# A change to a kernel

A Trainium2 kernel in Tile. Each change is traced through the code before it is run; then its result is given, and at the end why.

## The inputs

The reference program's inputs, by name, type and shape:

~~~text
L0_attn_a_x: float32 [4, 1024, 256]
L0_attn_a_W_dq: float32 [128, 256]
L0_attn_a_W_uq: float32 [256, 128]
L0_attn_a_W_dkv: float32 [128, 256]
L0_attn_a_W_uk: float32 [256, 128]
L0_attn_a_W_uv: float32 [256, 128]
L0_attn_a_W_o: float32 [256, 256]
L0_attn_b_conv_w: float32 [256, 4]
L0_attn_b_Wq: float32 [256, 128]
L0_attn_b_Wk: float32 [256, 128]
L0_attn_b_Wv: float32 [256, 256]
L0_attn_b_Wb: float32 [256, 4]
L0_attn_b_Wg: float32 [256, 256]
L0_attn_b_norm_w: float32 [64]
L0_attn_b_Wo: float32 [256, 256]
L0_ffn_wf: float32 [256, 256]
L0_ffn_uf: float32 [256, 256]
L0_ffn_bf: float32 [256]
L0_ffn_wi: float32 [256, 256]
L0_ffn_ui: float32 [256, 256]
L0_ffn_bi: float32 [256]
L0_ffn_wc: float32 [256, 256]
L0_ffn_uc: float32 [256, 256]
L0_ffn_bc: float32 [256]
L0_ffn_wo: float32 [256, 256]
L0_ffn_uo: float32 [256, 256]
L0_ffn_bo: float32 [256]
L0_ffn_in_c: float32 [256]
~~~

## The kernel

This version passes the check below. Parts that the changes do not touch are left out, as marked.

~~~python
import math
from contextlib import ExitStack
import concourse.bass as bass
import concourse.tile as tile
from concourse import mybir
from concourse.bass import ds
from concourse.masks import make_identity
from concourse._compat import with_exitstack
F32 = mybir.dt.float32
BF16 = mybir.dt.bfloat16
AF = mybir.ActivationFunctionType
ALU = mybir.AluOpType
AX = mybir.AxisListType
PSUM = bass.MemoryType.PSUM
P = 128
B, T, C = 4, 1024, 256
KC = C // P
TT = 32
NTL = T // TT
EPS = 1e-5
NEG = -1e30
NH, HS = 16, 16
QL = KVL = 128
H, DK, DV = 4, 32, 64
class Ctx:
    pass
def attention(k, w, x):
    nc, tc = k.nc, k.tc
    NT = T // P
    NG = NH // 4
    NU = B * NG
    ROW = HS
    STEPS = [
# ... lines 34 to 37 left out
    with ExitStack() as es:
        wp = es.enter_context(tc.tile_pool(name="a_w", bufs=1))
        big = es.enter_context(tc.tile_pool(name="a_big", bufs=1))
        sm = es.enter_context(tc.tile_pool(name="a_sm", bufs=2))
        dr = es.enter_context(tc.tile_pool(name="a_dram", bufs=2, space=bass.MemoryType.DRAM))
        pys = es.enter_context(tc.tile_pool(name="a_psy", bufs=1, space=PSUM))
        pss = es.enter_context(tc.tile_pool(name="a_pss", bufs=7, space=PSUM))
        batches = [Ctx() for _ in range(B)]
        units = [Ctx() for _ in range(NU)]
        for i, u in enumerate(units):
            u.b, u.g = divmod(i, NG)
        def load(b):
            bt = batches[b]
            bt.xa = big.tile([P, NT, C], F32, tag="xa", name="xa", bufs=3)
            for q in range(2):
                nc.sync.dma_start(
                    out=bt.xa[:, ds(4 * q, 4), :],
                    in_=x[b, ds(q * 512, 512), :].rearrange("(n p) d -> p n d", p=P),
                )
        load(0)
        wdqT = wp.tile([P, KC, QL], F32, name="wdqT")
        wdkvT = wp.tile([P, KC, KVL], F32, name="wdkvT")
        nc.scalar.dma_start(out=wdkvT, in_=w["W_dkvT"].rearrange("(k p) m -> p k m", p=P))
        nc.scalar.dma_start(out=wdqT, in_=w["W_dqT"].rearrange("(k p) m -> p k m", p=P))
        wq = wp.tile([P, C], F32, name="wq")
        wk = wp.tile([P, C], F32, name="wk")
        ve = wp.tile([P, C], F32, name="ve")
        mask = wp.tile([P, 512], F32, name="mask")
# ... lines 66 to 70 left out
        identb = wp.tile([P, P], BF16, name="identb")
        nc.vector.tensor_copy(identb, k.ident)
        mb = wp.tile([P, P], BF16, name="mb")
        nc.gpsimd.memset(mb, 0.0)
# ... lines 75 to 78 left out
        kbuf = [wp.tile([P, T], F32, name=f"k{i}") for i in range(3)]
        qbuf = [wp.tile([P, T], F32, name=f"q{i}") for i in range(3)]
        for i, t in enumerate(kbuf + qbuf):
            (nc.vector if i % 2 else nc.gpsimd).memset(t, 0.0)
        vb = [wp.tile([P, NT, NH, 32], F32, name=f"vb{i}") for i in range(2)]
        for t in vb:
            nc.gpsimd.memset(t, 0.0)
            nc.gpsimd.memset(t[:, :, :, ROW : ROW + 1], 1.0)
        prep = sm.tile([P, 4, 512], F32, tag="p", name="prep", bufs=3).rearrange("p j t -> p (j t)")
# ... lines 88 to 93 left out
        neg = sm.tile([P, 4, 512], F32, tag="p", name="neg", bufs=3).rearrange("p j t -> p (j t)")
# ... lines 95 to 103 left out
        ps = pss.tile([P, KC, P], F32, tag="s", name="ps_wq")
        for kc in range(KC):
            nc.tensor.transpose(ps[:, kc, :], wuq[:, kc, :], k.ident)
        nc.scalar.activation(wq, ps.rearrange("p k m -> p (k m)"), AF.Copy, scale=1.0 / math.sqrt(HS))
        ps = pss.tile([P, KVL], F32, tag="s", name="ps_p1")
        for kc in range(KC):
            nc.tensor.matmul(ps, wuq[:, kc, :], wuk[:, kc, :], start=kc == 0, stop=kc == KC - 1)
        nc.vector.tensor_copy(p1, ps)
        ps = pss.tile([P, C], F32, tag="s", name="ps_ke")
        nc.tensor.matmul(ps, p1, wdq, start=True, stop=True)
        nc.vector.tensor_copy(wk, ps)
        ps = pss.tile([P, C], F32, tag="s", name="ps_ve")
        for kc in range(KC):
            nc.tensor.matmul(ps, wuv[:, kc, :], woT[:, kc, :], start=kc == 0, stop=kc == KC - 1)
        nc.vector.tensor_copy(ve, ps)
        def stats(b, c):
            bt = batches[b]
            st = sm.tile([P, 2, 6], F32, tag="stats", name="stats")
            mv = sm.tile([P, 2, 2], F32, tag="mv", name="mv")
            rs = sm.tile([P, 2], F32, tag="rs", name="rs")
            for i in range(2):
                nc.vector.bn_stats(st[:, i, :], bt.xa[:, c + i, :])
                nc.vector.bn_aggr(mv[:, i, :], st[:, i, :])
            nc.gpsimd.tensor_scalar(rs, mv[:, :, 1], EPS, None, ALU.add)
            nc.gpsimd.tensor_tensor(rs, rs, k.mhalf[:, 0:2], ALU.pow)
            bt.xn = []
            for i in range(2):
                xn = sm.tile([P, C], F32, tag="xn", name="xn")
                nc.gpsimd.tensor_scalar(
                    xn, bt.xa[:, c + i, :], mv[:, i, 0:1], rs[:, i : i + 1], ALU.subtract, ALU.mult
                )
                bt.xn.append(xn)
        def turn(b, c, after=False):
            bt = batches[b]
            if c == 0 and not after:
                bt.xnT = big.tile([P, KC, NT, P], F32, tag="xnT", name="xnT")
            ps = pss.tile([P, KC, 2, P], F32, tag="s", name="ps_ln")
            for i in range(2):
                for kc in range(KC):
                    nc.tensor.transpose(ps[:, kc, i, :], bt.xn[i][:, ds(kc * P, P)], k.ident)
            if after:
                nc.scalar.copy(
                    k.xnT[:, :, b, ds(c * P, 2 * P)], ps.rearrange("p k n t -> p k (n t)")
                )
            else:
                nc.scalar.copy(bt.xnT[:, :, ds(c, 2), :], ps)
        def latent(b, n, name, wt):
            bt = batches[b]
            if n == 0:
                setattr(bt, name, big.tile([P, T], F32, tag=name, name=name))
            ps = pss.tile([P, 512], F32, tag="s", name="ps_lat")
            for kc in range(KC):
                nc.tensor.matmul(
                    ps, wt[:, kc, :], bt.xnT[:, kc, ds(4 * n, 4), :].rearrange("p n t -> p (n t)"),
                    start=kc == 0, stop=kc == KC - 1,
                )
            nc.scalar.copy(getattr(bt, name)[:, ds(n * 512, 512)], ps)
        def vals(b, j):
            bt = batches[b]
            ps = pss.tile([P, 2, C], F32, tag="s", name="ps_v")
            for i in range(2):
                nc.tensor.matmul(ps[:, i, :], bt.ckv[:, ds((j + i) * P, P)], ve, start=True, stop=True)
            nc.scalar.copy(
                vb[b % 2][:, ds(j, 2), :, 0:HS], ps.rearrange("p n (h d) -> p n h d", d=HS)
            )
        def feature(b, mc, n, name, wt, src):
            bt = batches[b]
            if mc == n == 0:
                setattr(bt, name, big.tile([P, KC, T], F32, tag=name, name=name))
            ps = pss.tile([P, 512], F32, tag="s", name="ps_f")
            nc.tensor.matmul(
                ps, wt[:, ds(mc * P, P)], getattr(bt, src)[:, ds(n * 512, 512)], start=True, stop=True
            )
            nc.scalar.copy(getattr(bt, name)[:, mc, ds(n * 512, 512)], ps)
        def heads(i):
            u = units[i]
            bt = batches[u.b]
            u.k, u.q = kbuf[i % 3], qbuf[i % 3]
            if i >= 3:
                nc.sync.dma_start(out=u.q[ds(ROW, 4, step=32), :], in_=u.q[ds(ROW + 1, 4, step=32), :])
            for dst, src in ((u.k, bt.kall), (u.q, bt.qall)):
                for j in range(4):
                    nc.sync.dma_start(
                        out=dst[ds(32 * j, HS), :],
                        in_=src[ds(64 * (u.g % 2) + HS * j, HS), u.g // 2, :],
                    )
        def of_batch(b):
            out = []
            for n in range(2):
                for c in (4 * n, 4 * n + 2):
                    out.append(lambda c=c: stats(b, c))
                    out.append(lambda c=c: turn(b, c))
            for n in range(2):
                out.append(lambda n=n: latent(b, n, "ckv", wdkvT))
                out.append(lambda n=n: latent(b, n, "qd", wdqT))
            for mc in range(KC):
                for n in range(2):
                    out.append(lambda mc=mc, n=n: feature(b, mc, n, "kall", wk, "ckv"))
                    out.append(lambda mc=mc, n=n: feature(b, mc, n, "qall", wq, "qd"))
            for j in range(0, NT, 2):
                out.append(lambda j=j: vals(b, j))
            return out
        def first_cells(g):
            f = k.f
            ps = pss.tile([P, KC], F32, tag="s", name="ps_z0")
            for m in range(KC):
                for kc in range(KC):
                    nc.tensor.matmul(
                        ps[:, m : m + 1], f["u" + g][:, kc, ds(m * P, P)], f["in_c"][:, kc : kc + 1],
                        start=kc == 0, stop=kc == KC - 1,
                    )
            nc.vector.tensor_tensor(f["z" + g], ps, f["b" + g], ALU.add)
        def rows(j):
            return ds(32 * j, 32)
        def quad(i, s):
            first = units[i + 1] if i + 1 < NU else None
            second = units[i] if i >= 0 else None
            qt, c0, n, half, kt = STEPS[s]
            if second is not None:
                p = sm.tile([P, 4, 512], F32, tag="p", name="p", bufs=3)
                second.p[s] = p
                q0 = 512 - n
            if first is not None and s == 0:
                first.m = sm.tile([P, 2, 4, 4], F32, tag="m", name="m")
                first.m0 = sm.tile([P, 4, 4], F32, tag="m0", name="m0")
            kinds = []
            if first is None or second is None:
                kinds.append([(first is not None, j) for j in range(4)])
            else:
                kinds += [[(False, 2), (True, 0), (False, 3), (True, 1)]]
                kinds += [[(False, 0), (True, 2), (False, 1), (True, 3)]]
            def make(kind):
                tiles = []
                diag = kt >= 4 * half
                for one, j in kind:
                    ps = pss.tile([P, 512], F32, tag="s", name="ps_s1" if one else "ps_s2")
                    tiles.append(ps)
                    if diag and not one:
                        nc.tensor.matmul(ps[:, :P], identb, mb, start=True, stop=True)
                for (one, j), ps in zip(kind, tiles):
                    if one:
                        nc.tensor.matmul(
                            ps[:, :n], first.q[rows(j), ds(qt * P, P)], first.k[rows(j), ds(c0, n)],
                            start=True, stop=True,
                        )
                    else:
                        nc.tensor.matmul(
                            ps[:, :n], second.k[rows(j), ds(kt * P, P)],
                            second.q[rows(j), ds(half * 512 + q0, n)], start=not diag, stop=True,
                            skip_group_check=diag,
                        )
                for (one, j), ps in zip(kind, tiles):
                    if not one:
                        nc.scalar.activation(p[:, j, q0:], ps[:, :n], AF.Exp)
                        continue
                    if c0 + n == (qt + 1) * P:
                        junk = sm.tile([P, 512], BF16, tag="junk", name="junk")
                        nc.vector.tensor_tensor_reduce(
                            out=junk[:, :n], in0=ps[:, :n], in1=mask[:, 512 - n :], scale=1.0,
                            scalar=-3e38 if qt < 4 else first.m0[:, j, qt - 4 : qt - 3],
                            op0=ALU.add, op1=ALU.max, accum_out=first.m[:, qt // 4, j, qt % 4 : qt % 4 + 1],
                        )
                    else:
                        nc.vector.tensor_reduce(
                            first.m0[:, j, qt - 4 : qt - 3], ps[:, :n], AX.X, ALU.max
                        )
            make(kinds[0])
# ... lines 271 to 274 left out
        def greatest(i, half):
            u = units[i]
            ps = pss.tile([16, P], F32, tag="s", name="ps_m")
            nc.tensor.transpose(ps, u.m[:, half].rearrange("p j q -> p (j q)"), k.ident)
            mT = sm.tile([16, P], F32, tag="mT", name="mT")
            nc.scalar.copy(mT, ps)
            d = dr.tile([16, P], F32, tag="md", name="md")
            nc.sync.dma_start(out=d, in_=mT)
            nc.sync.dma_start(
                out=u.q[ds(ROW, 4, step=32), ds(half * 512, 512)],
                in_=d.rearrange("(j q) t -> j (q t)", j=4),
            )
        def values(i, s):
# ... lines 288 to 291 left out
            if kt == 0:
                u.y = pys.tile([P, 512], F32, tag="y", name="ps_y")
# ... lines 294 to 298 left out
            if last:
                u.ys = sm.tile([P, 512], F32, tag="ys", name="ys")
                nc.scalar.copy(u.ys, u.y)
        def weighed(i, half):
            u = units[i]
            xa = batches[u.b].xa
            pt = pss.tile([P, 4, 4, 32], F32, tag="s", name="ps_yT")
            for n in range(4):
                nc.tensor.transpose(
                    pt[:, n].rearrange("p j r -> p (j r)"), u.ys[:, ds(n * P, P)], k.ident
                )
            rec = sm.tile([P, 4, 4], F32, tag="rec", name="rec")
            nc.vector.reciprocal(rec, pt[:, :, :, ROW])
            yt = sm.tile([P, 4, 4, HS], F32, tag="yt", name="yt")
# ... lines 313 to 316 left out
            nc.gpsimd.tensor_tensor(xs, xs, yt.rearrange("p n j d -> p n (j d)"), ALU.add)
            if u.g == NG - 1:
                nc.sync.dma_start(
                    out=k.x1[u.b, ds(512 * half, 512), :].rearrange("(n p) d -> p n d", p=P),
                    in_=xa[:, ds(4 * half, 4), :],
                )
        LAG = 2
        with tc.manual_schedule():
# ... lines 325 to 327 left out
            for b in range(1, 3):
                load(b)
            heads(0)
            heads(1)
            rest = now[16:]
            for i in range(-1, NU):
                if i >= 0 and i % NG == 0 and i // NG + 1 < B:
                    rest += of_batch(i // NG + 1)
                if i > NG and i % NG == 1:
                    for c in range(0, NT, 2):
                        rest.append(lambda b=i // NG - 1, c=c: stats(b, c))
                        rest.append(lambda b=i // NG - 1, c=c: turn(b, c, True))
                if i == NG + 1:
                    rest += [lambda g=g: first_cells(g) for g in "fic"]
                left = NG - 1 - i % NG if i >= 0 else 1
                share = -(-len(rest) // left) if left > 0 else len(rest)
                places = [[] for _ in range(24)]
                for a, f in enumerate(rest[:share]):
                    places[2 + a * 21 // max(share, 1)].append(f)
                rest = rest[share:]
                if i + 1 < NU:
                    places[10].append(lambda i=i: greatest(i + 1, 0))
                if 0 <= i < NU - 2:
                    places[18 if i % NG == 2 else 4].append(lambda i=i: heads(i + 2))
                if i >= 0:
                    units[i].p = {}
                    places[0].insert(0, lambda i=i: greatest(i, 1))
                    places[13].insert(0, lambda i=i: weighed(i, 0))
                if i >= 1:
                    places[5].insert(0, lambda i=i: weighed(i - 1, 1))
                for s in range(12):
                    run = quad(i, s)
                    next(run)
                    for f in places[2 * s]:
                        f()
                    at = i * 12 + s - LAG
                    if at >= 0:
                        values(*divmod(at, 12))
# ... lines 366 to 368 left out
                if i == 1:
                    k.load_ffn()
                if i == NG + 2:
                    load(B - 1)
            for at in range(NU * 12 - LAG, NU * 12):
                values(*divmod(at, 12))
            weighed(NU - 1, 1)
def feed_and_delta(k, w, out):
    nc, tc, f = k.nc, k.tc, k.f
    GT = 8
    SUB = 7
    LAG = GT + SUB + 3
    W = TT + 1
    with ExitStack() as es:
        wp = es.enter_context(tc.tile_pool(name="d_w", bufs=1))
        hp = es.enter_context(tc.tile_pool(name="d_h", bufs=6))
        big = es.enter_context(tc.tile_pool(name="d_big", bufs=1))
        sm = es.enter_context(tc.tile_pool(name="d_sm", bufs=1))
        kp = es.enter_context(tc.tile_pool(name="d_keep", bufs=LAG))
        io = es.enter_context(tc.tile_pool(name="d_io", bufs=2))
        dr = es.enter_context(tc.tile_pool(name="d_dram", bufs=2, space=bass.MemoryType.DRAM))
        pps = es.enter_context(tc.tile_pool(name="d_ps", bufs=2, space=PSUM))
        pzu = es.enter_context(tc.tile_pool(name="d_psz", bufs=1, space=PSUM))
        poo = es.enter_context(tc.tile_pool(name="d_pso", bufs=1, space=PSUM))
        pq = es.enter_context(tc.tile_pool(name="d_ps4", bufs=1, space=PSUM))
        wa = wp.tile([P, KC, 2 * P + H], F32, name="wa")
        wv = wp.tile([P, KC, C], F32, name="wv")
        wg = wp.tile([P, KC, C], F32, name="wg")
        wo = wp.tile([P, KC, C], F32, name="wo")
        cw = wp.tile([P, KC, 4], F32, name="cw")
        normw = wp.tile([P, 1], F32, name="normw")
# ... lines 400 to 407 left out
        half = wp.tile([P, H], F32, name="half")
        nc.gpsimd.memset(half, 0.5)
        mp = wp.tile([P, B, TT], F32, name="mp")
# ... lines 411 to 419 left out
        inv = [wp.tile([P, H, P], F32, name=f"inv{i}") for i in range(3)]
        for t in inv:
            nc.gpsimd.memset(t, 0.0)
        sbd = wp.tile([P, B, C], F32, name="sbd")
        nc.gpsimd.memset(sbd, 0.0)
        hist = wp.tile([P, KC, B, 3], F32, name="hist")
        nc.gpsimd.memset(hist, 0.0)
        BT = 4
        BL = BT * TT
        blocks = [Ctx() for _ in range(NTL // BT)]
        tiles = [Ctx() for _ in range(NTL)]
        groups = [Ctx() for _ in range(NTL // GT)]
        def enter(n):
            bl = blocks[n]
            bl.x = io.tile([P, BT, C], F32, tag="xb", name="xb", bufs=1)
            for b in range(B):
                nc.sync.dma_start(
                    out=bl.x[ds(b * TT, TT)],
                    in_=k.x2[b, ds(n * BL, BL), :].rearrange("(c t) d -> t c d", t=TT),
                )
        def stats(o, i):
            st = sm.tile([P, 2, 6], F32, tag="stats", name="stats")
            o.mv = sm.tile([P, 2, 2], F32, tag="mv", name="mv", bufs=2)
            for j in range(2):
                nc.vector.bn_stats(st[:, j, :], o.x[:, 2 * i + j, :])
                nc.vector.bn_aggr(o.mv[:, j, :], st[:, j, :])
        def spread(o):
            rs = o.rs = sm.tile([P, 2, 2], F32, tag="rs", name="rs")
            nc.gpsimd.tensor_scalar(rs[:, :, 0], o.mv[:, :, 1], EPS, None, ALU.add)
            nc.gpsimd.tensor_tensor(rs[:, :, 0], rs[:, :, 0], k.mhalf[:, 0:2], ALU.pow)
            nc.gpsimd.tensor_tensor(rs[:, :, 1], o.mv[:, :, 0], rs[:, :, 0], ALU.mult)
            nc.gpsimd.tensor_scalar(rs[:, :, 1], rs[:, :, 1], -1.0, None, ALU.mult)
        def norm(o, i):
            o.xn = []
            for j in range(2):
                xn = sm.tile([P, C], F32, tag="xn", name="xn", bufs=2)
                nc.scalar.activation(
                    xn, o.x[:, 2 * i + j, :], AF.Identity, bias=o.rs[:, j, 1:2], scale=o.rs[:, j, 0:1]
                )
                o.xn.append(xn)
        def padded(n):
            bl = blocks[n]
            bl.xp = big.tile([P, KC, B, 3 + BL], F32, tag="xp", name="xp")
            nc.gpsimd.tensor_copy(bl.xp[:, :, :, 0:3], hist)
        def norm_T(n, i):
            bl = blocks[n]
            ps = pps.tile([P, KC, B, 2, TT], F32, tag="ps1", name="ps_ln")
            for j in range(2):
                for kc in range(KC):
                    nc.tensor.transpose(ps[:, kc, :, j, :], bl.xn[j][:, ds(kc * P, P)], k.ident)
            nc.scalar.copy(
                bl.xp[:, :, :, ds(3 + 2 * i * TT, 2 * TT)], ps.rearrange("p k b c t -> p k b (c t)")
            )
            if i == 1:
                nc.gpsimd.tensor_copy(hist, bl.xp[:, :, :, BL:])
        def tap(n, kc):
            bl = blocks[n]
            if kc == 0:
                bl.h = hp.tile([P, KC, BT, B, TT], F32, tag="h", name="h")
            if kc == 0:
                bl.ch = []
            bl.ch.append(sm.tile([P, B, BL], F32, tag="ch", name="ch", bufs=2))
            nc.scalar.activation(bl.ch[kc], bl.xp[:, kc, :, 0:BL], AF.Copy, scale=cw[:, kc, 0:1])
        def conv(n, kc):
            bl = blocks[n]
            for i in range(1, 4):
                nc.vector.scalar_tensor_tensor(
                    bl.ch[kc], bl.xp[:, kc, :, ds(i, BL)], cw[:, kc, i : i + 1], bl.ch[kc], ALU.mult, ALU.add
                )
        def silu(n, kc):
            bl = blocks[n]
            nc.scalar.activation(
                bl.h[:, kc].rearrange("p c b t -> p b c t"),
                bl.ch[kc].rearrange("p b (c t) -> p b c t", t=TT), AF.Silu,
            )
        def hT(c, kc):
            return blocks[c // BT].h[:, kc, c % BT].rearrange("p b t -> p (b t)")
        def project(dst, c, wt):
            for kc in range(KC):
                nc.tensor.matmul(dst, hT(c, kc), wt[:, kc, :], start=kc == 0, stop=kc == KC - 1)
        def keys(c):
            r = tiles[c]
            pa = pps.tile([P, 2 * P + H], F32, tag="ps1", name="ps_kq")
            project(pa, c, wa)
            r.k = kp.tile([P, P], F32, tag="k", name="k", bufs=LAG + 1)
            r.q = sm.tile([P, P + H], F32, tag="q", name="q", bufs=2)
            nc.scalar.copy(r.k, pa[:, 0:P])
            nc.scalar.copy(r.q, pa[:, P:])
            r.sq = sm.tile([P, 2 * H, DK], F32, tag="sq", name="sq")
            sq = r.sq.rearrange("p h d -> p (h d)")
            nc.scalar.activation(sq[:, 0:P], r.k, AF.Square)
            nc.scalar.activation(sq[:, P:], r.q[:, 0:P], AF.Square)
        def lengths(c):
            r = tiles[c]
            rn = sm.tile([P, 2 * H], F32, tag="rn", name="rn")
# ... lines 515 to 522 left out
            r.nq = kp.tile([P, H], F32, tag="nq", name="nq", bufs=LAG + 1)
            nc.gpsimd.tensor_scalar(r.nq, rn[:, H:], EPS, None, ALU.mult)
        def vals(c):
            r = tiles[c]
            pv = pps.tile([P, C], F32, tag="ps1", name="ps_v")
            project(pv, c, wv)
            r.v = sm.tile([P, C], F32, tag="v", name="v", bufs=2)
            nc.scalar.copy(r.v, pv)
        def turn(c):
            r = tiles[c]
            pt = pps.tile([P, 2, P], F32, tag="ps1", name="ps_T")
            nc.tensor.transpose(pt[:, 0, :], r.k, k.ident)
            nc.tensor.transpose(pt[:, 1, :], r.q[:, 0:P], k.ident)
            r.kv = kp.tile([P, 4 * P], F32, tag="kv", name="kv")
            r.T = r.kv[:, 0 : 2 * P].rearrange("p (a t) -> p a t", a=2)
            nc.scalar.copy(r.T, pt)
        def products(c):
            r, g = tiles[c], groups[c // GT]
            ps = pq.tile([P, H, 512], F32, tag="ps4", name="ps_a")
# ... lines 542 to 544 left out
            if c % GT == 0:
                g.a = dr.tile([GT, B, H, TT, W], F32, tag="ad", name="ad")
            at = sm.tile([P, H, B, W], F32, tag="at", name="at")
# ... lines 548 to 557 left out
        def scores(t):
            r = tiles[t]
            ps = pq.tile([P, H, 512], F32, tag="ps4", name="ps_p")
            for h in range(H):
                rows = ds(DK * h, DK)
                nc.tensor.matmul(ps[:, h, 0:P], r.T[rows, 0, :], r.T[rows, 1, :], start=True, stop=True)
            r.pm = sm.tile([P, H, P], F32, tag="pm", name="pm")
            nc.vector.tensor_tensor(
                r.pm, ps[:, :, 0:P],
                mp.rearrange("p b t -> p (b t)").unsqueeze(1).broadcast_to([P, H, P]), ALU.mult,
            )
        def fetch(g):
            g.m = big.tile([P, TT, W], F32, tag="m", name="m")
            nc.sync.dma_start(out=g.m, in_=g.a.rearrange("c b h j i -> (c b h) j i"))
        def substitution(g):
            m = g.m
            g.c = sm.tile([P, 2, TT], F32, tag="gc", name="gc")
# ... lines 575 to 584 left out
            def finish(c0, n):
                cols = m[:, :, ds(c0, n)]
                nc.gpsimd.tensor_tensor(
                    cols, cols, g.c[:, 0].unsqueeze(2).broadcast_to([P, TT, n]), ALU.mult
                )
                nc.gpsimd.affine_select(
                    out=cols, in_=cols, compare_op=ALU.is_ge, fill=0.0, base=c0,
                    pattern=[[-1, TT], [1, n]], channel_multiplier=0,
                )
                nc.gpsimd.tensor_copy(diag[:, ds(c0, n)], g.c[:, 0, ds(c0, n)])
            for j in range(1, TT - 1):
                n = TT - 1 - j
                t = sm.tile([P, 256], F32, tag="mt", name="mt", bufs=2)
# ... lines 598 to 609 left out
            g.d = dr.tile([GT, B, H, TT, TT], F32, tag="md", name="md")
            nc.sync.dma_start(out=g.d.rearrange("c b h j i -> (c b h) j i"), in_=m[:, :, 0:TT])
            yield 0
        TOTAL = 1400 + sum(2 * j * (TT - 1 - j) + 200 for j in range(1, TT - 1))
        def substitute(s, share):
            g, i = divmod(s - GT - 2, GT)
            if s < GT + 2 or i >= SUB or g >= len(groups):
                return
            g = groups[g]
            if i == 0 and not hasattr(g, "run"):
                g.run, g.done = substitution(g), 0
            want = TOTAL * (i + share) / SUB
            while g.done < want - 100 or (i == SUB - 1 and share == 1):
                n = next(g.run, None)
                if n is None:
                    break
                g.done += n
        def place(c):
            r, g = tiles[c], groups[c // GT]
            r.inv = inv[c % len(inv)]
            for b in range(B):
                nc.sync.dma_start(
                    out=r.inv[ds(b * TT, TT), :, ds(b * TT, TT)],
                    in_=g.d[c % GT, b].rearrange("h j i -> j h i"),
                )
        def from_state(t):
            r = tiles[t]
            r.po = poo.tile([P, C], F32, tag="o", name="ps_o")
            r.z = r.kv[:, 2 * P :]
            if t == 0:
                return
            pz = pzu.tile([P, C], F32, tag="zu", name="ps_z")
            for a, dst in ((0, pz), (1, r.po)):
                for b in range(B):
                    cols = ds(b * TT, TT)
                    nc.tensor.matmul(
                        dst[cols, :], r.T[:, a, cols], sbd[:, b, :], start=True, stop=a == 0,
                        skip_group_check=a == 1,
                    )
                if a == 0:
                    z = sm.tile([P, C], F32, tag="z", name="z")
                    nc.vector.tensor_tensor(z, r.z, pz, ALU.subtract)
                    r.z = z
        def solve(t):
            r = tiles[t]
            pu = pzu.tile([P, C], F32, tag="zu", name="ps_u")
            for h in range(H):
                cols = ds(h * DV, DV)
                nc.tensor.matmul(pu[:, cols], r.inv[:, h, :], r.z[:, cols], start=True, stop=True)
            r.u = sm.tile([P, C], F32, tag="u", name="u")
            nc.scalar.copy(r.u, pu)
        def state(t):
            r = tiles[t]
            if t == NTL - 1:
                return
            pd = pq.tile([P, B, 512], F32, tag="ps4", name="ps_d")
            for b in range(B):
                rows = ds(b * TT, TT)
                nc.tensor.matmul(pd[:, b, 0:C], r.k[rows, :], r.u[rows, :], start=True, stop=True)
            for h in range(H):
                rows, cols = ds(DK * h, DK), ds(DV * h, DV)
# ... lines 671 to 673 left out
        def gate(t):
            r = tiles[t]
            pg = pps.tile([P, C], F32, tag="ps1", name="ps_g")
            project(pg, t, wg)
            r.gs = sm.tile([P, C], F32, tag="gs", name="gs", bufs=2)
            nc.scalar.activation(r.gs, pg, AF.Silu)
        def within(t):
            r = tiles[t]
            for h in range(H):
                cols = ds(h * DV, DV)
                nc.tensor.matmul(
                    r.po[:, cols], r.pm[:, h, :], r.u[:, cols], start=t == 0, stop=True,
                    skip_group_check=True,
                )
            r.osq = sm.tile([P, H, DV], F32, tag="osq", name="osq")
            nc.scalar.activation(r.osq.rearrange("p h d -> p (h d)"), r.po, AF.Square)
        def scale(t):
            r = tiles[t]
            r.og = sm.tile([P, H, DV], F32, tag="og", name="og", bufs=2)
            nc.vector.tensor_tensor(r.og.rearrange("p h d -> p (h d)"), r.po, r.gs, ALU.mult)
            ms = sm.tile([P, H], F32, tag="ms", name="ms")
            nc.vector.tensor_reduce(ms, r.osq, AX.X, ALU.add)
            nc.gpsimd.tensor_scalar(ms, ms, 1.0 / DV, None, ALU.mult)
            nc.gpsimd.tensor_tensor(ms, ms, r.nq, ALU.add)
            nc.gpsimd.tensor_tensor(ms, ms, k.mhalf[:, 0:H], ALU.pow)
            nc.gpsimd.tensor_tensor(r.og, r.og, ms.unsqueeze(2).broadcast_to([P, H, DV]), ALU.mult)
        def turn_out(t):
            r = tiles[t]
            pt = pps.tile([P, KC, P], F32, tag="ps1", name="ps_oT")
            for kc in range(KC):
                nc.tensor.transpose(pt[:, kc, :], r.og[:, ds(2 * kc, 2), :], k.ident)
            r.oT = sm.tile([P, KC, P], F32, tag="oT", name="oT")
            nc.scalar.copy(r.oT, pt)
        def regain(n):
            bl = blocks[n]
            bl.r = io.tile([P, BT, C], F32, tag="xr", name="xr")
            for b in range(B):
                nc.sync.dma_start(
                    out=bl.r[ds(b * TT, TT)],
                    in_=k.x2[b, ds(n * BL, BL), :].rearrange("(c t) d -> t c d", t=TT),
                )
        def result(t):
            r, bl = tiles[t], blocks[t // BT]
            pf = pps.tile([P, C], F32, tag="ps1", name="ps_f")
            for kc in range(KC):
                nc.tensor.matmul(pf, r.oT[:, kc, :], wo[:, kc, :], start=kc == 0, stop=kc == KC - 1)
            y = sm.tile([P, C], F32, tag="f", name="f", bufs=2)
            nc.scalar.copy(y, pf)
            xs = bl.r[:, t % BT, :]
            nc.gpsimd.tensor_tensor(xs, xs, y, ALU.add)
            if t % BT == BT - 1:
                n = t // BT
                for b in range(B):
                    nc.sync.dma_start(
                        out=k.x3[b, ds(n * BL, BL), :].rearrange("(c t) d -> t c d", t=TT),
                        in_=bl.r[ds(b * TT, TT)],
                    )
        banks = [(pps, "ps1"), (pzu, "zu"), (pps, "ps1"), (poo, "o")]
        state_ = Ctx()
        e = wp.tile([P, NTL // BT, C], F32, name="e")
        def gates(n, t, m):
            if t == m == 0:
                state_.new, state_.bank = [], 0
            if m == 0:
                state_.cur, state_.new = state_.new, []
            cols = ds(n * 512, 512)
            act = []
            for g, fn in (("f", AF.Sigmoid), ("i", AF.Sigmoid), ("c", AF.Tanh)):
                pool, tag = banks[state_.bank % len(banks)]
                state_.bank += 1
                ps = pool.tile([P, 512], F32, tag=tag, name="ps_gate")
                for kc in range(KC):
                    nc.tensor.matmul(
                        ps, f["w" + g][:, kc, ds(m * P, P)], k.xnT[:, kc, t, cols],
                        start=kc == 0, stop=t == 0 and kc == KC - 1,
                    )
                if t > 0:
                    for kc in range(KC):
                        nc.tensor.matmul(
                            ps, f["u" + g][:, kc, ds(m * P, P)], state_.cur[kc],
                            start=False, stop=kc == KC - 1,
                        )
                bias = f[("z" if t == 0 else "b") + g]
                a = kp.tile([P, 512], F32, tag="kv", name="gate")
                nc.scalar.activation(a, ps, fn, bias=bias[:, m : m + 1])
                act.append(a)
            new = kp.tile([P, 512], F32, tag="kv", name="cell")
            nc.gpsimd.tensor_tensor(act[1], act[1], act[2], ALU.mult)
            if t == 0:
                nc.vector.scalar_tensor_tensor(
                    new, act[0], f["in_c"][:, m : m + 1], act[1], ALU.mult, ALU.add
                )
            else:
                nc.vector.tensor_tensor(act[0], act[0], state_.cur[m], ALU.mult)
                nc.vector.tensor_tensor(new, act[0], act[1], ALU.add)
            state_.new.append(new)
        def extra(q, new):
            ps = pps.tile([P, C], F32, tag="ps1", name="ps_e")
            for kc in range(KC):
                nc.tensor.matmul(
                    ps, new[kc][:, ds(q % 4 * P, P)], f["uo"][:, kc, :], start=kc == 0, stop=kc == KC - 1
                )
            nc.vector.tensor_tensor(e[:, q, :], ps, f["bo"], ALU.add)
        posns = [Ctx() for _ in range(NTL // BT)]
        def residual(q, x, name):
            posns[q].x = io.tile([P, B, C], F32, tag="xi", name=name)
            nc.sync.dma_start(out=posns[q].x, in_=x[:, ds(q * P, P), :].rearrange("b p d -> p b d"))
        def fed(q, b, to):
            x = posns[q].x
            ps = pps.tile([P, C], F32, tag="ps1", name="ps_h")
            for kc in range(KC):
                nc.tensor.matmul(
                    ps, k.xnT[:, kc, b, ds(q * P, P)], f["wo"][:, kc, :], start=kc == 0, stop=kc == KC - 1
                )
            h = sm.tile([P, C], F32, tag="hh", name="hh", bufs=2)
            nc.vector.tensor_tensor(h, ps, e[:, q, :], ALU.add)
            nc.scalar.activation(h, h, AF.Tanh)
            nc.gpsimd.tensor_tensor(x[:, b, :], x[:, b, :], h, ALU.add)
            if b == B - 1:
                nc.sync.dma_start(out=to[:, ds(q * P, P), :].rearrange("b p d -> p b d"), in_=x)
        def turned(o, dst):
            ps = pps.tile([P, KC, 2, P], F32, tag="ps1", name="ps_ln")
            for j in range(2):
                for kc in range(KC):
                    nc.tensor.transpose(ps[:, kc, j, :], o.xn[j][:, ds(kc * P, P)], k.ident)
            nc.scalar.copy(dst, ps)
        def woven(groups, shadows):
            done = 0
            for i, g in enumerate(groups):
                g()
                upto = len(shadows) * (i + 1) // len(groups)
                for a in shadows[done:upto]:
                    a()
                done = upto
        def half_gates(n):
            return [lambda t=t, m=m: gates(n, t, m) for t in range(B) for m in range(KC)]
        def last_norms():
            o = Ctx()
            def get(n):
                o.x = io.tile([P, 4, C], F32, tag="xi", name="xl")
                nc.sync.dma_start(
                    out=o.x, in_=k.x1[B - 1, ds(n * 512, 512), :].rearrange("(n p) d -> p n d", p=P)
                )
            parts = []
            for n in range(2):
                parts.append(lambda n=n: get(n))
                for i in range(2):
                    at = n * 512 + i * 2 * P
                    parts.append(lambda i=i: (stats(o, i), spread(o)))
                    parts.append(lambda i=i: norm(o, i))
                    parts.append(lambda at=at: turned(
                        o, k.xnT[:, :, B - 1, ds(at, 2 * P)].rearrange("p k (n t) -> p k n t", n=2)
                    ))
            return parts
        def second_norm(q, i):
            return [
                lambda: stats(posns[q], i), lambda: spread(posns[q]), lambda: norm(posns[q], i),
                lambda: turned(posns[q], k.xnT[:, :, ds(2 * i, 2), ds(q * P, P)]),
            ]
        with tc.manual_schedule():
            NQ = NTL // BT
# ... lines 835 to 837 left out
            AHEAD = 3
            for q in range(AHEAD):
                shadows.append(lambda q=q: residual(q, k.x1, "x1"))
                shadows += [lambda q=q, b=b: fed(q, b, k.x2) for b in range(B)]
                if q == 0:
                    shadows.append(lambda: enter(0))
            for i in range(2):
                shadows.append(lambda i=i: stats(blocks[0], i))
                shadows.append(lambda i=i: (spread(blocks[0]), norm(blocks[0], i)))
                if i == 0:
# ... lines 848 to 853 left out
            for kc in range(KC):
                silu(0, kc)
            new = state_.new
            for q in range(NQ // 2, NQ):
                extra(q, new)
            stats(blocks[1], 0)
            later = {}
            for q in range(NQ):
                for i in range(2):
                    s = max(NTL + 2 * q + i, BT * q + LAG + 6 + i)
                    if s < NTL + LAG + 1:
                        later[s] = (q, i)
            for s in range(NTL + LAG + 1):
                c = s if s < NTL else None
                c1 = s - 1 if 0 <= s - 1 < NTL else None
                t = s - LAG if 0 <= s - LAG < NTL else None
                t1 = s - LAG - 1 if 0 <= s - LAG - 1 < NTL else None
                tn = s - LAG + 1 if 0 <= s - LAG + 1 < NTL else None
                n, i = s // BT + 1, s % BT
                normed = n < len(blocks) and i < 2
                convolved = n < len(blocks) and i >= 2
                q, b = s // BT + AHEAD, s % BT
                feeding = q < NQ
                second = second_norm(*later[s]) if s in later else None
                soon = later.get(s + 1)
                if (s - 1) % GT == 0 and 0 < (s - 1) // GT <= len(groups):
                    fetch(groups[(s - 1) // GT - 1])
                if tn is not None:
                    place(tn)
                if t is not None and t % BT == 0:
                    regain(t // BT)
                if feeding and b == 0:
                    residual(q, k.x1, "x1")
                if soon is not None and soon[1] == 0:
                    residual(soon[0], k.x3, "x3")
                if t is not None:
                    from_state(t)
                    scores(t)
                if normed:
                    spread(blocks[n])
                if second is not None:
                    second[1]()
                if c1 is not None:
                    turn(c1)
                    lengths(c1)
                if convolved:
                    tap(n, i - 2)
                substitute(s, 0.6 if normed else 1)
                if t is not None:
                    solve(t)
                if c is not None:
                    keys(c)
                if t is not None:
                    state(t)
                if t1 is not None:
                    turn_out(t1)
                if normed:
                    if i == 0:
                        padded(n)
                    norm(blocks[n], i)
                if second is not None:
                    second[2]()
                if t is not None:
                    within(t)
                    scale(t)
                if c is not None:
                    vals(c)
                if tn is not None:
                    gate(tn)
                if convolved:
                    conv(n, i - 2)
                if feeding:
                    fed(q, b, k.x2)
                substitute(s, 1)
                if normed and i == 0:
                    stats(blocks[n], 1)
                if c1 is not None:
                    products(c1)
                if t1 is not None:
                    result(t1)
                if normed:
                    norm_T(n, i)
                if normed and i == 1 and n + 1 < len(blocks):
                    enter(n + 1)
                if second is not None:
                    second[3]()
                if soon is not None:
                    second_norm(*soon)[0]()
                if convolved:
                    silu(n, i - 2)
                if i == 3 and n + 1 < len(blocks):
                    stats(blocks[n + 1], 0)
            rest = [(q, i) for q in range(NQ) for i in range(2) if (q, i) not in later.values()]
            shadows = []
            for q, i in rest:
                if i == 0:
                    shadows.append(lambda q=q: residual(q, k.x3, "x3"))
                shadows += second_norm(q, i)
            woven(half_gates(0), shadows)
            new = state_.new
            shadows = [lambda q=q: extra(q, new) for q in range(NQ // 2)]
            for q in range(NQ // 2):
                shadows.append(lambda q=q: residual(q, k.x3, "x3"))
                shadows += [lambda q=q, b=b: fed(q, b, out) for b in range(B)]
            woven(half_gates(1), shadows)
            new = state_.new
            for q in range(NQ // 2, NQ):
                extra(q, new)
            for q in range(NQ // 2, NQ):
                residual(q, k.x3, "x3")
                for b in range(B):
                    fed(q, b, out)
@with_exitstack
def model_kernel(ctx, tc, w, out):
# ... lines 968 to 970 left out
    const = ctx.enter_context(tc.tile_pool(name="const", bufs=1))
    dram = ctx.enter_context(tc.tile_pool(name="dram", bufs=1, space=bass.MemoryType.DRAM))
    k.ident = const.tile([P, P], F32, name="ident")
    make_identity(nc, k.ident)
    k.mhalf = const.tile([P, 8], F32, name="mhalf")
    nc.gpsimd.memset(k.mhalf, -0.5)
    k.xnT = const.tile([P, KC, B, T], F32, name="xnT")
    k.x1, k.x2, k.x3 = (dram.tile([B, T, C], F32, name=f"x{i}") for i in (1, 2, 3))
    f = k.f = {}
    for g in "fico":
        for a in "wu":
            f[a + g] = const.tile([P, KC, C], F32, name=f"ffn_{a}{g}")
    for n in ("bf", "bi", "bc", "in_c", "zf", "zi", "zc"):
        f[n] = const.tile([P, KC], F32, name=f"ffn_{n}")
    f["bo"] = const.tile([P, C], F32, name="ffn_bo")
    def load_ffn():
        for g in "fico":
            for a in "wu":
                nc.sync.dma_start(out=f[a + g], in_=w[f"{a}{g}T"].rearrange("(k p) m -> p k m", p=P))
        for n in ("bf", "bi", "bc", "in_c"):
            nc.sync.dma_start(out=f[n], in_=w[n].rearrange("(k p) -> p k", p=P))
        nc.sync.dma_start(out=f["bo"], in_=w["bo"].partition_broadcast(P))
# ... lines 993 to 995 left out
_INS = [
    ("x", "L0_attn_a_x", False),
    ("W_dq", "L0_attn_a_W_dq", False),
    ("W_dqT", "L0_attn_a_W_dq", True),
    ("W_uq", "L0_attn_a_W_uq", False),
    ("W_dkvT", "L0_attn_a_W_dkv", True),
    ("W_uk", "L0_attn_a_W_uk", False),
    ("W_uv", "L0_attn_a_W_uv", False),
    ("W_oT", "L0_attn_a_W_o", True),
    ("conv_w", "L0_attn_b_conv_w", False),
    ("Wq", "L0_attn_b_Wq", False),
    ("Wk", "L0_attn_b_Wk", False),
    ("Wv", "L0_attn_b_Wv", False),
    ("Wb", "L0_attn_b_Wb", False),
    ("Wg", "L0_attn_b_Wg", False),
    ("norm_w", "L0_attn_b_norm_w", False),
    ("Wo", "L0_attn_b_Wo", False),
    ("wfT", "L0_ffn_wf", True),
    ("ufT", "L0_ffn_uf", True),
    ("bf", "L0_ffn_bf", False),
    ("wiT", "L0_ffn_wi", True),
    ("uiT", "L0_ffn_ui", True),
    ("bi", "L0_ffn_bi", False),
    ("wcT", "L0_ffn_wc", True),
    ("ucT", "L0_ffn_uc", True),
    ("bc", "L0_ffn_bc", False),
    ("woT", "L0_ffn_wo", True),
    ("uoT", "L0_ffn_uo", True),
    ("bo", "L0_ffn_bo", False),
    ("in_c", "L0_ffn_in_c", False),
]
def kernel(**inputs):
# ... lines 1028 to 1031 left out
    from concourse.bass_utils import run_bass_kernel_spmd as _run
    nc = _bacc.Bacc("TRN2", target_bir_lowering=False, num_devices=1)
    arrays, args = {}, {}
    for name, of, transposed in _INS:
        a = _np.asarray(inputs[of])
        a = _np.ascontiguousarray(a.T if transposed else a)
        arrays[f"in_{name}_dram"] = a
        args[name] = nc.dram_tensor(
            f"in_{name}_dram", a.shape, _mybir.dt.from_np(a.dtype), kind="ExternalInput"
        ).ap()
    out = nc.dram_tensor("out_0_dram", (B, T, C), F32, kind="ExternalOutput").ap()
    with _tile.TileContext(nc) as tc:
        model_kernel(tc, args, out)
    r = _run(nc, [arrays], core_ids=[0])
    return r.results[0]["out_0_dram"]
~~~

## The check

Each version is built for the chip and then run in the instruction-level simulator with its race detector on. The run must end, and the outputs must be finite and agree with the reference within bounds. A version can fail by a data race, a semaphore race, a deadlock, NaN or inf, wrong values, a read of memory that it has not written, or a refusal by the build. The simulator fills memory that was never written with NaN and refuses most reads of bytes that still belong to an earlier tile. Tile gives a tile its slot at its first write; tiles of one tag take their slots in the order in which the code first writes them, while other ready work may be reordered; a deadlock over slots is found when the kernel is built.

## Change 1, to the kernel above

~~~diff
--- before.py
+++ after.py
@@ -48,6 +48,7 @@
             u.b, u.g = divmod(i, NG)
         def load(b):
             bt = batches[b]
+            bt.xn = {}
             bt.xa = big.tile([P, NT, C], F32, tag="xa", name="xa", bufs=3)
             for q in range(2):
                 nc.sync.dma_start(
@@ -126,13 +127,13 @@
                 nc.vector.bn_aggr(mv[:, i, :], st[:, i, :])
             nc.gpsimd.tensor_scalar(rs, mv[:, :, 1], EPS, None, ALU.add)
             nc.gpsimd.tensor_tensor(rs, rs, k.mhalf[:, 0:2], ALU.pow)
-            bt.xn = []
+            bt.xn[c] = []
             for i in range(2):
-                xn = sm.tile([P, C], F32, tag="xn", name="xn")
+                xn = sm.tile([P, C], F32, tag="xn", name="xn", bufs=4)
                 nc.gpsimd.tensor_scalar(
                     xn, bt.xa[:, c + i, :], mv[:, i, 0:1], rs[:, i : i + 1], ALU.subtract, ALU.mult
                 )
-                bt.xn.append(xn)
+                bt.xn[c].append(xn)
         def turn(b, c, after=False):
             bt = batches[b]
             if c == 0 and not after:
@@ -140,7 +141,7 @@
             ps = pss.tile([P, KC, 2, P], F32, tag="s", name="ps_ln")
             for i in range(2):
                 for kc in range(KC):
-                    nc.tensor.transpose(ps[:, kc, i, :], bt.xn[i][:, ds(kc * P, P)], k.ident)
+                    nc.tensor.transpose(ps[:, kc, i, :], bt.xn[c][i][:, ds(kc * P, P)], k.ident)
             if after:
                 nc.scalar.copy(
                     k.xnT[:, :, b, ds(c * P, 2 * P)], ps.rearrange("p k n t -> p k (n t)")
@@ -187,12 +188,14 @@
                         out=dst[ds(32 * j, HS), :],
                         in_=src[ds(64 * (u.g % 2) + HS * j, HS), u.g // 2, :],
                     )
+        def normed(b, after=False):
+            out = [lambda c=c: stats(b, c) for c in range(0, NT, 2)]
+            for i, c in enumerate(range(0, NT, 2)):
+                out.insert(min(2 * i + 2, len(out)), lambda c=c: turn(b, c, after))
+            return out
         def of_batch(b):
             out = []
-            for n in range(2):
-                for c in (4 * n, 4 * n + 2):
-                    out.append(lambda c=c: stats(b, c))
-                    out.append(lambda c=c: turn(b, c))
+            out += normed(b)
             for n in range(2):
                 out.append(lambda n=n: latent(b, n, "ckv", wdkvT))
                 out.append(lambda n=n: latent(b, n, "qd", wdqT))
@@ -334,9 +337,12 @@
                 if i >= 0 and i % NG == 0 and i // NG + 1 < B:
                     rest += of_batch(i // NG + 1)
                 if i > NG and i % NG == 1:
-                    for c in range(0, NT, 2):
-                        rest.append(lambda b=i // NG - 1, c=c: stats(b, c))
-                        rest.append(lambda b=i // NG - 1, c=c: turn(b, c, True))
+                    late = normed(i // NG - 1, True)
+                    early = rest[: (len(rest) + 1) // 2] if i // NG + 1 < B else rest
+                    rest = rest[len(early) :]
+                    mixed = [(j / len(late), f) for j, f in enumerate(late)]
+                    mixed += [((j + 0.5) / len(early), f) for j, f in enumerate(early)]
+                    rest = [f for _, f in sorted(mixed, key=lambda a: a[0])] + rest
                 if i == NG + 1:
                     rest += [lambda g=g: first_cells(g) for g in "fic"]
                 left = NG - 1 - i % NG if i >= 0 else 1
@@ -778,9 +784,9 @@
         def residual(q, x, name):
             posns[q].x = io.tile([P, B, C], F32, tag="xi", name=name)
             nc.sync.dma_start(out=posns[q].x, in_=x[:, ds(q * P, P), :].rearrange("b p d -> p b d"))
-        def fed(q, b, to):
+        def fed(q, b, to, bank=(pps, "ps1")):
             x = posns[q].x
-            ps = pps.tile([P, C], F32, tag="ps1", name="ps_h")
+            ps = bank[0].tile([P, C], F32, tag=bank[1], name="ps_h")
             for kc in range(KC):
                 nc.tensor.matmul(
                     ps, k.xnT[:, kc, b, ds(q * P, P)], f["wo"][:, kc, :], start=kc == 0, stop=kc == KC - 1
@@ -875,7 +881,7 @@
                 q, b = s // BT + AHEAD, s % BT
                 feeding = q < NQ
                 second = second_norm(*later[s]) if s in later else None
-                soon = later.get(s + 1)
+                soon, early = later.get(s + 1), later.get(s + 3)
                 if (s - 1) % GT == 0 and 0 < (s - 1) // GT <= len(groups):
                     fetch(groups[(s - 1) // GT - 1])
                 if tn is not None:
@@ -884,8 +890,6 @@
                     regain(t // BT)
                 if feeding and b == 0:
                     residual(q, k.x1, "x1")
-                if soon is not None and soon[1] == 0:
-                    residual(soon[0], k.x3, "x3")
                 if t is not None:
                     from_state(t)
                     scores(t)
@@ -913,6 +917,8 @@
                     norm(blocks[n], i)
                 if second is not None:
                     second[2]()
+                if early is not None and early[1] == 0:
+                    residual(early[0], k.x3, "x3")
                 if t is not None:
                     within(t)
                     scale(t)
@@ -920,10 +926,10 @@
                     vals(c)
                 if tn is not None:
                     gate(tn)
+                if feeding:
+                    fed(q, b, k.x2, banks[1 + s % 2 * 2] if s < LAG else banks[0])
                 if convolved:
                     conv(n, i - 2)
-                if feeding:
-                    fed(q, b, k.x2)
                 substitute(s, 1)
                 if normed and i == 0:
                     stats(blocks[n], 1)
~~~

### Trace

1. The hunks, in order.
   - `load`: adds `bt.xn = {}`, a Python name only.
   - `stats` and `turn`: `xn` is kept per `c`; the tag "xn" of `a_sm` goes from 2 to 4 slots.
   - `normed`, `of_batch`: the order of `stats` and `turn` becomes staggered.
   - Unit loop: the late norms are interleaved with half of `rest`.
   - `fed`: takes a `bank` argument, a PSUM pool and tag.
   - Main loop: `early = later.get(s + 3)`. The `residual(..., k.x3, "x3")` that ran at `soon` (s + 1) at the head of the step is removed, and is issued for `early` after `second[2]()` (tag "xi", DRAM `x3`).
   - `fed` moves ahead of `conv` and uses `banks[1 + s % 2 * 2]` while `s < LAG`.

2. Are the keys of `bt.xn` present before use? `load(0)` runs first, `load(1)` and `load(2)` ahead of the unit loop, and `load(3)` at the end of i = 6. `of_batch(3)` is appended at i = 8, so every dict exists. The late pass overwrites key c in its own `stats` before its own `turn`.

3. The order from `normed`, by hand: [s0,s2,s4,s6]; t0 goes in at 2, t2 at 4, t4 at min(6,6), t6 at min(8,7). The result is s0 s2 t0 s4 t2 s6 t4 t6. s0 and s2 fill four slots; s4 needs the first two, whose readers are the transposes of t0, written earlier. No slot waits on a later reader. `mv` and `rs` are consumed inside `stats`, so their two slots suffice.

4. Do two normed sequences mix over the tag "xn"? At i = 4, `of_batch(2)` gives 8 + 4 + 8 + 4 = 24 items; left = 3, so share = 8, exactly the normed part. At i = 5 `rest` has 16 items; `early` is the first 8 (four `latent`, four `feature` with mc = 0). Mixed gives 16, plus 8, plus three `first_cells`, making 27; share 14, then 13 at i = 6. At i = 9 the total is 24, split 12 and 12. At i = 13 `rest` is empty, so the comprehension over `early` never divides. The sequences never overlap.

5. Could the reordering disturb `kall` or `xa`? At i = 5 `heads(7)`, the last reader of batch 1's `kall`, sits in place 4. The first `feature` is item a = 9, place 2 + 189 // 14 = 15, after it. `heads(8)` is in place 18 of i = 6; the last mc = 0 feature is item 1 there, place 3. `load(3)` takes batch 0's `xa` slot after i = 6, by which time all 27 items have been issued. Order is kept.

6. Space: two more `xn` slots add 2048 bytes per partition. Printed tiles: const 50944 (xnT 32768, eight weights 16384, `bo` 1024, `ident` 512, small 256); `a_w` 65024; `a_big` 57344 (`xa` 24576, `xnT` 8192, `ckv` and `qd` 8192, `kall` and `qall` 16384); `a_sm` 38656 with `xn` at 4096. The sum is 211968 bytes. The Trainium skill's SBUF page gives about 208 KiB usable, about 212,800 bytes, so the printed tiles fit with about 900 over. Tiles in the left-out lines cannot be counted, so this stays an open but unproved risk.

7. The banks of `fed`. LAG = 8 + 7 + 3 = 18. Even s takes ("zu", `pzu`), odd s takes ("o", `poo`), one slot each. `from_state` first asks for "o" at s = 18 (t = 0), and `solve` for "zu" at the same step; `fed` has returned to "ps1" by then. Each `ps_h` is read by one `nc.vector.tensor_tensor(h, ps, e[:, q, :], ALU.add)`, after which the slot is free. A [P, C] F32 tile is 1 KiB, inside one bank. This closes.

8. `fed` ahead of `conv`: `fed` touches `h`, `x` and `k.x2`; `conv` touches `bl.ch`. There is no shared tile. `enter(n + 1)` at i = 1 reads x2 block s // 4 + 2, whose store was written in code two steps earlier. Nothing changes there.

9. The moved `residual`: who writes the rows of `x3` that it reads, and when? The writer is `result(t1)` with t1 = s − 19; it stores only `if t % BT == BT - 1`, so block q is stored at t1 = 4q + 3, step s = 4q + 22, near that step's end. The read is `x[:, ds(q * P, P), :]`, the same 128 rows, as BL = 128.
   `later` has s = max(32 + 2q + i, 4q + 24 + i). With i = 0 the read is now issued three steps before:
   - q = 0: 32 − 3 = 29, stored at 22.
   - q = 3: 38 − 3 = 35, stored at 34.
   - q = 4: 40 − 3 = 37, stored at 38.
   - q = 5: 44 − 3 = 41, stored at 42.
   - q = 6: 48 − 3 = 45, stored at 46.
   With the removed line the reads of q = 4, 5, 6 were issued at 39, 43, 47, after the stores. From q = 4 on the load now precedes its only writer.

10. Could something still order or fill those bytes? Dependencies are tracked from accesses in code order, so the load at s = 37 sees no earlier write of rows 512 to 639; the later store merely waits for the load. `k.x3` is one `dram.tile` with `bufs=1`, and its only printed writer is `result`. The rows are therefore unwritten when read, and hold NaN in the simulator.

11. The slot for that load: "xi" has two. At s = 37 it takes q = 2's slot, whose last reader is `second[2]()` of (2, 1), written just above in the same step. No deadlock arises.

12. Weighing: the space margin in step 6 is only possible, since the unseen tiles cannot be summed. Step 9 holds on every schedule, since no write of those rows precedes the read in code. The forecast is that the load of `x3` block 4 at s = 37 reads DRAM never written; NaN further on would be its consequence.

Verdict before the run: it reads memory that it has not written, or goes out of bounds (chance of passing: 3 in 100).

### Result

The version produced NaN or inf.

~~~text
NonfiniteError: x3_70 has 131072 nan elements, 100%
~~~

## Trying a fix

Step 9 found it: blocks 4, 5 and 6 of `k.x3` are loaded before `result` stores them. The message's `x3_70` is the DRAM tile `k.x3`; 131072 is P * B * C, the rows that one load reads. Lookahead 2 after `result(t1)` keeps the load early yet ordered.

~~~diff
--- before.py
+++ after.py
@@ -882,5 +882,5 @@
                 feeding = q < NQ
                 second = second_norm(*later[s]) if s in later else None
-                soon, early = later.get(s + 1), later.get(s + 3)
+                soon, early = later.get(s + 1), later.get(s + 2)
                 if (s - 1) % GT == 0 and 0 < (s - 1) // GT <= len(groups):
                     fetch(groups[(s - 1) // GT - 1])
@@ -918,6 +918,4 @@
                 if second is not None:
                     second[2]()
-                if early is not None and early[1] == 0:
-                    residual(early[0], k.x3, "x3")
                 if t is not None:
                     within(t)
@@ -938,4 +936,6 @@
                 if t1 is not None:
                     result(t1)
+                if early is not None and early[1] == 0:
+                    residual(early[0], k.x3, "x3")
                 if normed:
                     norm_T(n, i)
~~~

Blocks 4, 5 and 6 now load at s = 38, 42 and 46, each just after the store in the same step; blocks 0 to 3 were stored earlier. Block 7 still loads after the loop. The two "xi" slots suffice: block 4 takes block 2's, last read at s = 37. No tile is added. What remains is a fault that the NaN hid, perhaps in the borrowed banks or the reordered norms, though the trace closed both. Chance of passing: 93 in 100.

The patched version passed the check.

The run confirms that blocks 4, 5 and 6 are stored before they are loaded, and that no second fault stops the check; the patched version was not run on a chip. It cures the fault. It gives up one step of lead, plus the part of a step from `second[2]()` to `result(t1)`, also for blocks 0 to 3, which were already safe. Loading at `soon`, as before the change, would also be ordered.

## Why change 1 failed

Dependencies follow the order in which the code writes the accesses: a load written before its only writer gets no dependency on it. A tile in DRAM does not fill itself, so the code must place the store first. Before the change, the load for (q, 0) was written at `soon`, at 4q + 23 for blocks 4 to 6, after the store. A chip would be harmed too: the load would fetch whatever DRAM held, so values would be wrong (not run).

The trace in hindsight. The forecast was right: the unwritten rows of `x3` were the cause, met as NaN when the load read them. Step 9 decided it, and step 10 added that no other printed writer exists.

The words "From q = 4 on" in step 9 cover q = 4, 5 and 6 only: for q = 7 the formula gives s = 52, which is not below 51, so that block stays out of `later` and is loaded after the main loop. The words "two steps earlier" in step 8 hold from s = 5 on: at s = 1, `enter(2)` reads a block that the main loop does not store, since it feeds from block 3 on; the `fed` calls of block 2 are among the `shadows` listed before that loop. That leaves the conclusion of step 8 as it was.

The counts hold on recount: the order in step 3, 24 and 27 items in step 4, 211968 bytes in step 6, the slot of q = 2 in step 11. Step 6 left space open because of left-out lines; the result settles it, since the program was built and ran, and the patched version keeps the same tiles in `a_sm`. Step 12 called that risk only possible, which was fair.

To carry over. When a load is issued more steps ahead in a software pipeline, recompute for every block the step of its load and the step of the store that fills its rows. Include the blocks where the other branch of a `max` sets the schedule, and where both fall in one step, compare their places within it.
